# A change to a kernel

A Trainium2 kernel in Tile. Each change is traced through the code before it is run; then its result is given, and at the end why.

## The inputs

From the reference program:

~~~python
kernel_name = 'mk_recurrent_d2_jaxref_r8_923da4'
~~~

The reference program's inputs, by name, type and shape:

~~~text
L0_attn_x: float32 [16, 256, 128]
L0_attn_conv_w: float32 [128, 1, 4]
L0_attn_conv_b: float32 [128]
L0_attn_W_r: float32 [128, 128]
L0_attn_b_r: float32 [128]
L0_attn_W_i: float32 [128, 128]
L0_attn_b_i: float32 [128]
L0_attn_log_a: float32 [128]
L0_attn_W_out: float32 [128, 128]
L0_attn_gamma: float32 [128]
L0_ffn_ln1_g: float32 [128]
L0_ffn_ln1_b: float32 [128]
L0_ffn_w_qkv: float32 [128, 384]
L0_ffn_b_qkv: float32 [384]
L0_ffn_w_o: float32 [128, 128]
L0_ffn_b_o: float32 [128]
L0_ffn_ln2_g: float32 [128]
L0_ffn_ln2_b: float32 [128]
L0_ffn_gate_w: float32 [128, 8]
L0_ffn_gate_b: float32 [8]
L0_ffn_W1: float32 [8, 128, 512]
L0_ffn_b1: float32 [8, 512]
L0_ffn_W2: float32 [8, 512, 128]
L0_ffn_b2: float32 [8, 128]
L1_attn_qkv_w: float32 [384, 128]
L1_attn_q_norm_w: float32 [8]
L1_attn_q_norm_b: float32 [8]
L1_attn_k_norm_w: float32 [8]
L1_attn_k_norm_b: float32 [8]
L1_attn_proj_w: float32 [128, 128]
L1_attn_proj_b: float32 [128]
L1_ffn_w_gate: float32 [352, 128]
L1_ffn_w_up: float32 [352, 128]
L1_ffn_w_down: float32 [128, 352]
~~~

## The kernel

This version passes the check below. Parts that the changes do not touch are left out, as marked.

~~~python
from contextlib import ExitStack
import numpy as np
import concourse.bass as bass
import concourse.tile as tile
from concourse import mybir
from concourse._compat import with_exitstack
from concourse.masks import make_identity, make_upper_triangular
F32 = mybir.dt.float32
F32R = mybir.dt.float32r
U32 = mybir.dt.uint32
I32 = mybir.dt.int32
AF = mybir.ActivationFunctionType
# ... lines 13 to 16 left out
P = 128
D = 128
B = 16
L = 256
NTOK = B * L
TB = 512
SEQS = [1, 1] + [2] * 6 + [1, 1]
# ... lines 24 to 29 left out
E = 8
DFF = 512
NFC = DFF // P
GTILES = [2 * n // P + E - 1 for n in GTOK]
MAXT = max(GTILES)
NXN, NX2, NX1, NON, NVX = 4, 2, 2, 3, 4
# ... lines 36 to 41 left out
V_QNW, V_QNB, V_KNW, V_KNB, V_BV = 14, 15, 16, 17, 18
V_B1 = 19
NV = V_B1 + E * NFC
R_GAMMA, R_BO, R_PB, R_GB, R_IOTA = 0, 128, 256, 384, 392
NR = 400
# ... lines 47 to 52 stand in the diff
    tc: tile.TileContext,
    x: bass.AP,
    vecs: bass.AP,
    rows: bass.AP,
    wmat: bass.AP,
    w1: bass.AP,
    w2: bass.AP,
    b2: bass.AP,
    wgu: bass.AP,
# ... lines 62 to 68 stand in the diff
    p3 = ctx.enter_context(tc.tile_pool(name="p3", bufs=3))
    sm = ctx.enter_context(tc.tile_pool(name="sm", bufs=3))
    dram = ctx.enter_context(tc.tile_pool(name="dram", bufs=1, space=bass.MemoryType.DRAM))
    psum = ctx.enter_context(tc.tile_pool(name="psum", bufs=8, space=bass.MemoryType.PSUM))
# ... lines 73 to 79 stand in the diff
        return ap.rearrange("p (t d) -> p t d", d=D)
    def tok(name, tag, nt, bufs=1):
        return tiles(buf(name, tag, nt * D, bufs))
    def tmp(name, n=TB, dtype=F32):
        return buf(name, "tmp", n, 11, dtype)
    def ttok(name, nt):
        return tiles(tmp(name, nt * D))
    def load_x(i, name):
        nt, _, tb = dims(i)
# ... lines 89 to 124 left out
    def bc(ap, k):
        return ap.unsqueeze(2).to_broadcast([ap.shape[0], ap.shape[1], k])
    def bt(ap, k):
        return ap.unsqueeze(1).to_broadcast([ap.shape[0], k, ap.shape[1]])
# ... lines 129 to 135 left out
    def inv_sqrt(dst, src, mul, eps):
        nc.gpsimd.tensor_scalar(dst, src, mul, eps, ALU.mult, ALU.add)
        nc.gpsimd.tensor_tensor(dst, dst, neghalf.to_broadcast(list(dst.shape)), ALU.pow)
    def normalize(dst, src, eps, name):
        nt = src.shape[1]
        st = sm.tile([P, nt, 6], F32, tag="st", name=f"st_{name}")
        mv = sm.tile([P, nt, 2], F32, tag="mv", name=f"mv_{name}")
        rstd = sm.tile([P, nt], F32, tag="rstd", name=f"rstd_{name}")
        for t in range(nt):
            nc.vector.bn_stats(st[:, t, :], src[:, t, :])
# ... lines 146 to 157 stand in the diff
        for t in range(nt):
            nc.tensor.transpose(pt[:, t * P : (t + 1) * P], src[:, t, :], ident)
        return pt
    def fp4(src, n, name, parts=P, twice=False):
# ... lines 162 to 168 left out
        pin(nc.vector.tensor_reduce(am, blocks(src), AX.X, ALU.max, apply_absolute_value=True))
        nc.vector.tensor_scalar(am, am, 1.0 / 6.0, 2e-12 if twice else 1e-12, ALU.mult, ALU.max)
        nc.vector.tensor_scalar(rs, am, 1.0 + 2.0**-22, None, ALU.mult)
        nc.vector.reciprocal(rs, rs)
# ... lines 173 to 185 stand in the diff
    b2hi = sm.tile([16, D], F32R, tag="b2hi", name="b2hi", bufs=1)
    b2p = cp.tile([16, D], F32R, name="b2p")
    def load_experts():
# ... lines 189 to 198 stand in the diff
    z = v(V_LOGA)
    nc.scalar.activation(la[:, 0:1], z, AF.Abs)
    nc.scalar.activation(la[:, 0:1], la[:, 0:1], AF.Exp, scale=-1.0)
    nc.vector.tensor_scalar(la[:, 1:2], la[:, 0:1], 1.0, None, ALU.add)
    nc.vector.tensor_scalar(la[:, 2:3], la[:, 1:2], 1.0, None, ALU.subtract)
    nc.vector.tensor_sub(la[:, 2:3], la[:, 0:1], la[:, 2:3])
    nc.vector.reciprocal(la[:, 3:4], la[:, 1:2])
    nc.vector.tensor_mul(la[:, 2:3], la[:, 2:3], la[:, 3:4])
    nc.scalar.activation(la[:, 4:5], la[:, 1:2], AF.Ln)
# ... lines 208 to 222 left out
    nc.vector.tensor_copy(bvb, v(V_BV).to_broadcast([P, D]))
    pbo = bank("pbo")
# ... lines 225 to 234 left out
    raw_gu = p1.tile([P, 2, 4, D], F32, tag="qk", name="raw_gu")[:88]
    def load_gate():
        for a in range(2):
            wq = yield from fp4(raw_gu[:, a].rearrange("p n k -> p (n k)"), 4 * D, f"wgu{a}", parts=88)
            pt = bank(f"ptw{a}")
# ... lines 240 to 244 left out
        raw_d = p1.tile([P, I1], F32, tag="qk", name="raw_d")
        nc.gpsimd.dma_start(out=raw_d, in_=wdn)
        wq = yield from fp4(raw_d, I1, "wdn")
        pt = bank("ptwd")
# ... lines 249 to 251 left out
    vxs = [cp.tile([P, TB // P, H * 24], F32, name=f"vx{k}") for k in range(NVX)]
# ... lines 253 to 256 left out
    qds = [dram.tile([4, P, TB], F32, name=f"qd{k}") for k in range(4)]
    kds = [dram.tile([4, P, TB], F32, name=f"kd{k}") for k in range(4)]
    def fill_operands(ds):
# ... lines 260 to 262 left out
        for d in ds:
            for src in (zero, one)[: 1 + (any(d is k for k in kds))]:
                pin(
                    nc.sync.dma_start(
                        out=d.rearrange("j (g r) t -> r (j g) t", g=4)[KS : KS + src.shape[0]],
# ... lines 268 to 274 left out
    def fill_slots():
        zero = tmp("zeros")
        nc.gpsimd.memset(zero, 0.0)
        for k in range(2):
            n = GTOK[k] * E * D // P
            have = 0
            for end in (n, E * max(GTOK[k::2]) * D // P):
                if end > have:
                    dst = hsl[k][have * P // D : end * P // D].rearrange("(p n) d -> p (n d)", p=P)
# ... lines 284 to 298 stand in the diff
        nt, ns, tb = dims(i)
        xn = xns[i]
        pt = transposed(xn, f"x{i}")
        ptv = pt.rearrange("p (s l) -> p s l", s=ns)
        xT = tmp(f"xT{i}", tb)
        xTv = xT.rearrange("p (s l) -> p s l", s=ns)
        nc.scalar.copy(xT, pt)
# ... lines 306 to 317 stand in the diff
            nc.tensor.matmul(pg, wm[:, w0 : w0 + P], xc, start=True, stop=True)
            gt = tmp(f"gate_{nm}{i}", tb)
            nc.scalar.activation(gt, pg, AF.Tanh, bias=sv[:, k : k + 1], scale=0.5)
# ... lines 321 to 340 stand in the diff
                po[:, t, :], hs[:, t * P : (t + 1) * P], wm[:, W_OUT : W_OUT + P], start=True, stop=True
            )
        sq = ttok(f"sq{i}", nt)
        ms = sm.tile([P, 4], F32, tag="ms", name=f"ms{i}")[:, :nt]
# ... lines 345 to 351 stand in the diff
                s0[:, t, :],
                po[:, t, :],
                ms[:, t : t + 1],
                row[:, R_GAMMA : R_GAMMA + D],
                ALU.mult,
# ... lines 357 to 363 stand in the diff
        for nm, (hi, lo), d, order in (
            ("Q", parts[0], qds[2 * lay + i % 2], (0, 0, 1)),
            ("K", parts[1], kds[2 * lay + i % 2], (0, 1, 0)),
        ):
# ... lines 368 to 385 stand in the diff
        yield from normalize(hp, xn, 1e-5, f"b{i}")
# ... lines 387 to 393 stand in the diff
            nc.tensor.matmul(
                pq, wm[:, W_QKV + k * P : W_QKV + (k + 1) * P], hT, start=True, stop=True
            )
            hi = tmp(f"{nm}hi{i}", tb, F32R)
            lo = tmp(f"{nm}lo{i}", tb, F32R)
# ... lines 399 to 407 stand in the diff
                pv[:, t, :],
                hT[:, t * P : (t + 1) * P],
                wm[:, W_QKV + 2 * P : W_QKV + 3 * P],
                start=True,
                stop=True,
            )
        nc.scalar.copy(
# ... lines 415 to 423 stand in the diff
        for jp in range(2):
            for qc in range(2):
                for g in range(4):
                    r = 32 * g
                    ps = bank(f"ps{nm_}{qc}{jp}{g}").rearrange("p (j k) -> p j k", j=2)
                    for jj in range(2):
                        j = 2 * jp + jj
                        nc.tensor.matmul(
                            ps[:, jj, :],
                            QA[r : r + KS, j, qc * P : (qc + 1) * P],
                            KA[r : r + KS, j, :],
                            start=True,
                            stop=True,
                        )
                    h = 8 * jp + g
# ... lines 439 to 453 stand in the diff
        nmT = sm.tile([2 * H, L], F32R, tag="nmT", name=f"nmT{nm_}", bufs=2)
        nc.scalar.copy(nmT, pn.bitcast(F32))
        nd = dram.tile([2, 4, 4, L], F32, tag="nd", name=f"nd{nm_}", bufs=3)
# ... lines 457 to 466 stand in the diff
        if s == 0:
            ons[lay, i] = tok(f"on{lay}_{i}", "on", dims(i)[0], NON)
        po = bank(f"po{nm_}").rearrange("p (b q) -> p b q", b=2)
        ee = {}
        def weights(h):
            j, r = h // 4, 32 * (h % 4)
            ps = bank(f"pst{nm_}{h}").rearrange("p (c q) -> p c q", c=2)
# ... lines 474 to 481 left out
            ee[h] = p1.tile([P, 2, L], F32, tag="ee", name=f"ee{nm_}{h}", bufs=6)
            nc.scalar.activation(ee[h], ps, AF.Exp)
        def sums(b, jj, kc):
            for gg in range(4):
                h = 8 * b + 2 * gg + jj
                c = 48 * (h // 2) + 16 * jj
                nc.tensor.matmul(
                    po[32 * gg : 32 * gg + 32, b, :],
                    vx[:, 2 * s + kc, c : c + 32],
                    ee[h][:, kc, :],
                    start=(jj == 0 and kc == 0),
                    stop=(jj == 1 and kc == 1),
                )
        for b in range(2):
# ... lines 496 to 511 stand in the diff
                nc.tensor.transpose(pq[:, c, b, :], oTs[:, b, c * P : (c + 1) * P], ident)
        pqv = pq.rearrange("p c b (h m) -> p (c b h) m", m=16)
        rd = sm.tile([P, 2 * H], F32, tag="rd", name=f"rd{nm_}", bufs=2)
        nc.vector.reciprocal(rd, pqv[:, :, DK])
        nc.vector.tensor_tensor(
            ons[lay, i][:, 2 * s : 2 * s + 2, :].rearrange("p t (h d) -> p (t h) d", d=DK),
            pqv[:, :, :DK],
# ... lines 519 to 533 stand in the diff
            nc.tensor.matmul(
                po[:, t, :], oT[:, t * P : (t + 1) * P], wm[:, w0 : w0 + P], start=True, stop=True
            )
        return po
    def finish_0(i):
        nt, ns, tb = dims(i)
        x2 = x2s[i] = tok(f"x2{i}", "x2", nt, NX2)
        padd(x2, xns[i], bt(bo, nt))
# ... lines 542 to 555 stand in the diff
        padd(g1, g1, x1s.pop(i))
        nc.sync.dma_start(
            out=out[o : o + tb, :].rearrange("(t p) d -> p t d", p=P), in_=g1
        )
        tell("out", i)
    def prepare_2(i):
        nt, ns, tb = dims(i)
        g = GROUP[i]
        x2 = x2s.pop(i)
        hp = ttok(f"h2p{i}", nt)
        yield from normalize(hp, x2, 1e-5, f"c{i}")
# ... lines 567 to 573 stand in the diff
                pl[:, t, :], h2T[:, t * P : (t + 1) * P], wm[:, W_GATE : W_GATE + E], start=True, stop=True
# ... lines 575 to 581 stand in the diff
            nc.vector.max(m8[:, t, :], lg[:, t, :])
            nc.vector.max_index(i8[:, t, :], m8[:, t, :], lg[:, t, :])
        top = sm.tile([P, 2, 4], F32, tag="top", name=f"top{i}")[:, :, :nt]
        nc.vector.tensor_copy(top.rearrange("p k t -> p t k"), i8[:, :, 0:2])
# ... lines 586 to 595 left out
        else:
            nc.vector.tensor_copy(sofar[:, 0], counts.pop(g).bitcast(F32))
        for t in range(nt):
            nc.vector.tensor_tensor(
# ... lines 600 to 606 stand in the diff
        nc.tensor.matmul(pe[:, nt], onesr, sofar[:, nt], start=True, stop=True)
        at = sm.tile([P, 5, E], F32, tag="at", name=f"at{i}")[:, : nt + 1]
        nc.vector.tensor_tensor(at[:, :nt], pe[:, :nt], bt(room(g), nt), ALU.add)
        nc.vector.tensor_copy(at[:, nt], pe[:, nt])
        pk = sm.tile([P, 2, 4, E], F32, tag="pk", name=f"pk{i}")[:, :, :nt]
        for k in range(2):
            nc.vector.tensor_tensor(pk[:, k], oh[:, k], at[:, :nt], ALU.mult)
# ... lines 614 to 617 left out
        for t in range(nt):
            for k in range(2):
                put = nc.gpsimd.indirect_dma_start(
                    out=hsl[g % 2][: E * GTOK[g]],
                    out_offset=bass.IndirectOffsetOnAxis(ap=slot[:, k, t : t + 1], axis=0),
                    in_=hp[:, t, :],
                    in_offset=None,
                )
# ... lines 626 to 638 stand in the diff
        routes[i] = oh, pos, gw
        if i == GROUPS[g][-1]:
            assign(g, at[:, nt])
    rooms, jobs, puts = {}, {}, {}
    def room(g):
        n = GTOK[g]
        if n not in rooms:
            rooms[n] = cp.tile([P, E], F32, name=f"room{n}")
            nc.vector.tensor_scalar(rooms[n], row[:, R_IOTA : R_IOTA + E], float(n), None, ALU.mult)
        return rooms[n]
    def assign(g, cnt):
# ... lines 650 to 657 left out
        nc.vector.tensor_scalar(left, tiles_, -float(P), float(GTOK[g]), ALU.mult, ALU.add)
        shift = sm.tile([P, E], F32, tag="shift", name=f"shift{g}", bufs=2)
        nc.vector.scalar_tensor_tensor(shift, base, float(P), room(g), ALU.mult, ALU.subtract)
# ... lines 661 to 667 left out
        nc.vector.scalar_tensor_tensor(rw, num[:, 1 : 1 + n], float(P), rw, ALU.mult, ALU.add)
        at = sm.tile([P, 3, MAXT + 1], I32, tag="job", name=f"job{g}", bufs=2)[:, :, :n]
        nc.vector.tensor_scalar(at[:, 0], rw, float(E * GTOK[g] - P), None, ALU.min)
        nc.vector.tensor_scalar(at[:, 1], ex, float(P), None, ALU.mult)
        nc.vector.tensor_scalar(at[:, 2], ex, float(DFF), None, ALU.mult)
        oh16 = sm.tile([16, MAXT], F32R, tag="oh16", name=f"oh16{g}", bufs=2)[:, :n]
        nc.vector.tensor_scalar(oh16, ex[:16], low[:, 0:1], None, ALU.is_equal)
# ... lines 675 to 678 left out
        for j in range(0, n, 16):
            m = min(16, n - j)
            pr = tmp(f"pr{g}_{j}", m * NFC * E).rearrange("p (j c e) -> p j c e", c=NFC, e=E)
            pmul(
                pr,
                ohe[:, j : j + m].unsqueeze(2).to_broadcast([P, m, NFC, E]),
                b1v.unsqueeze(1).to_broadcast([P, m, NFC, E]),
# ... lines 686 to 692 stand in the diff
            ap, engines=(engine,), min_val=0, max_val=top, skip_runtime_bounds_check_because=clamped
        )[1]
    def experts(g):
        n = GTILES[g]
        job, oh16, bias, _ = jobs[g]
        w1f = w1.rearrange("e p f -> (e p) f")
        w2f = w2s.rearrange("p e c d -> p (e c d)")
        raws, hTs, w1s, hids, offs, wregs = {}, {}, {}, {}, {}, {}
        def load_rows(c):
# ... lines 702 to 704 left out
            raws[c] = hr = tiles(buf(f"hr{g}_{c}", "hr", m * P, 2))
            for q in range(m):
                get = nc.sync.dma_start(out=hr[:, q, :], in_=hsl[g % 2][bass.ds(rr[q], P), :])
                for put in puts[g]:
                    tc.add_manual_dep(get.ins, put, SYNC)
        def load_w1(j):
            w1s[j] = buf(f"w1t{g}_{j}", "w1t", DFF, W1BUFS)
            nc.sync.dma_start(out=w1s[j], in_=w1f[bass.ds(wregs[j // 4][j % 4], P), :])
        def split_rows(c):
            hr = raws.pop(c)
            m = hr.shape[1] * P
            pt = transposed(hr, f"hs{g}_{c}")
            hTs[c] = hT = buf(f"hsT{g}_{c}", "hsT", m, 2)
            nc.scalar.activation(hT, pt, AF.Identity, bias=v(V_LN2B), scale=v(V_LN2G))
            offs[c] = regs(job[0:1, 2, 4 * c : 4 * c + m // P], ENG.PE, (E - 1) * DFF)
# ... lines 720 to 733 stand in the diff
                wt = w1s.pop(j)
                hids[j] = p1.tile([P, NFC, P], F32, tag="hid", name=f"hid{g}_{j}", bufs=3)
                for fc in range(NFC):
                    nc.tensor.matmul(
                        ph[:, fc, :],
                        wt[:, fc * P : (fc + 1) * P],
                        hTs[c][:, q * P : (q + 1) * P],
                        start=True,
                        stop=True,
                    )
                for fc in range(NFC):
# ... lines 745 to 765 stand in the diff
                    po[:, q % 2, :],
                    hid[:, fc, :],
                    w2f[:, bass.ds(offs[c][q] + fc * D, D)],
                    start=False,
# ... lines 770 to 785 stand in the diff
        oh, pos, gw = routes.pop(i)
        shift = jobs[g][3]
        pk = sm.tile([P, 2 * 4, E], F32, tag="pk", name=f"pk2{i}")[:, : 2 * nt]
        for k in range(2):
# ... lines 790 to 800 left out
                    in_=osl[g % 2][: P * GTILES[g]],
                    in_offset=bass.IndirectOffsetOnAxis(ap=row_[:, k, t : t + 1], axis=0),
                )
        xb = load_x(i, "xr")
# ... lines 805 to 811 stand in the diff
            for t in range(nt):
# ... lines 813 to 826 stand in the diff
        xn1 = xn1s[i] = tok(f"xn1{i}", "xn1", nt)
        yield from normalize(xn1, x1, 1e-5, f"d{i}")
        tell("xn1", i)
# ... lines 830 to 837 stand in the diff
        for t in range(nt):
            pq = bank(f"pqkv{i}_{t}")[:, : 3 * D]
            nc.tensor.matmul(
                pq, xnT[:, t * P : (t + 1) * P], wm[:, W_QKV1 : W_QKV1 + 3 * D], start=True, stop=True
            )
            nc.scalar.copy(qk[:, t, :], pq[:, : 2 * D])
            nc.scalar.activation(sqs[t // 2][:, t % 2], pq[:, : 2 * D], AF.Square)
            nc.scalar.copy(
# ... lines 846 to 856 stand in the diff
                sq.rearrange("p t (h d) -> p (t h) d", d=DK),
                AX.X,
# ... lines 859 to 877 stand in the diff
        nc.vector.tensor_reduce(km, kf.rearrange("p (s l) -> p s l", s=ns), AX.X, ALU.add)
        nc.vector.tensor_scalar(km, km, 1.0 / L, None, ALU.mult)
        for s in range(ns):
            sl = slice(s * L, (s + 1) * L)
# ... lines 882 to 885 left out
    def feed_forward(i):
        nt, ns, tb = dims(i)
        xn1 = xn1s.pop(i)
        xq = yield from fp4(xn1.rearrange("p t d -> p (t d)"), tb, f"x{i}")
        tell("xq", i)
# ... lines 891 to 897 stand in the diff
            hh = p1.tile([P, 2, I1], F32, tag="hh", name=f"hh{i}_{t2}")
            for tt in range(2):
                t = 2 * t2 + tt
                pu = [bank(f"pu{i}_{t}{a}")[:, :I1] for a in range(2)]
                for a in range(2):
                    nc.tensor.matmul(
                        pu[a],
                        xqT[:, t * P : (t + 1) * P],
                        wguT[:, a * I1 : (a + 1) * I1],
                        start=True,
# ... lines 908 to 917 stand in the diff
                pt = bank(f"pth{i}_{t}")[:, : 3 * P].rearrange("p (c q) -> p c q", c=3)
                hqT = p1.tile([P, 3, P], F32, tag="hqT", name=f"hqT{i}_{t}", bufs=2)
                for c, (k0, kn) in enumerate(CH):
# ... lines 921 to 975 stand in the diff
        (lay, i) for n in range(NBLK + AHEAD) for lay, i in ((0, n), (1, n - AHEAD)) if 0 <= i < NBLK
    ]
    units = [(lay, i, s) for lay, i in order for s in range(SEQS[i])]
    spawn(chain(*(largest(*u) for u in units)))
# ... lines 980 to 995 stand in the diff
    def loaded(lay, i):
        return [("ops", lay, i, SEQS[i] - 1)] if 0 <= i < NBLK else []
    for i in range(NBLK):
        seqs = range(SEQS[i])
        g = GROUP[i]
        spawn(
            prepare_0(i),
            prio=2,
            keys=after("s0", i - NXN) + loaded(0, i - 2) + ([("qk", 0, i - 1)] if i else []),
        )
        spawn(recurrence(i), prio=1, keys=after("s0", i - 1) + [("ops", 0, i, 0)])
        spawn(
            prepare_2(i),
            prio=2,
            keys=after("h2", i - 1) + ([("moe", g - 2)] if g > 1 else []) + [("x2", i), ("fill", g % 2)],
        )
        spawn(finish_0(i), prio=2, keys=after("h2", i - NX2) + [("on", 0, i, s) for s in seqs])
        spawn(add_gate(i), prio=1, keys=after("out", i - NX1) + after("x1", i - 1) + [("moe", g), ("s0", i)])
        spawn(prepare_1(i), prio=2, keys=after("xq", i - 1) + loaded(1, i - 2) + [("x1", i)])
        spawn(
            feed_forward(i), prio=2, keys=after("g1", i - 1) + [("xn1", i), ("qk", 1, i), ("gate",)]
        )
        spawn(finish_1(i), prio=2, keys=[("g1", i)] + [("on", 1, i, s) for s in seqs])
    fill_operands(qds[:1] + kds[:1])
    spawn(load_rest(), keys=[("ops", 0, 0, 0)])
# ... lines 1021 to 1027 stand in the diff
    n = {k: np.asarray(a) for k, a in inputs.items()}
    l0 = {k[8:]: a for k, a in n.items() if k.startswith("L0_attn_")}
    f0 = {k[7:]: a for k, a in n.items() if k.startswith("L0_ffn_")}
    l1 = {k[8:]: a for k, a in n.items() if k.startswith("L1_attn_")}
    f1 = {k[7:]: a for k, a in n.items() if k.startswith("L1_ffn_")}
    shape = l0["x"].shape
    def col(a):
        return a.reshape(-1, 1)
    vecs = np.concatenate(
        [
# ... lines 1038 to 1048 left out
            col(np.tile(l1["q_norm_w"], H)),
            col(np.tile(l1["q_norm_b"], H)),
            col(np.tile(l1["k_norm_w"], H)),
            col(np.tile(l1["k_norm_b"], H)),
# ... lines 1053 to 1057 left out
    rows = np.concatenate(
        [l0["gamma"], f0["b_o"], l1["proj_b"], f0["gate_b"], np.arange(E, dtype=np.float32)]
    )
    wmat = np.concatenate(
# ... lines 1062 to 1073 left out
    arrays = {
# ... lines 1075 to 1081 left out
        "wgu": np.concatenate([f1["w_gate"], f1["w_up"]], axis=0),
        "wdn": f1["w_down"],
    }
    arrays = {f"in_{k}": np.ascontiguousarray(a) for k, a in arrays.items()}
    nc = bacc.Bacc("TRN2", target_bir_lowering=False, num_devices=1)
    args = [nc.dram_tensor(k, a.shape, F32, kind="ExternalInput").ap() for k, a in arrays.items()]
    args.append(nc.dram_tensor("out_x", (NTOK, D), F32, kind="ExternalOutput").ap())
    with tile.TileContext(nc) as tc:
        recurrent_block_kernel(tc, *args)
    r = run_bass_kernel_spmd(nc, [arrays], core_ids=[0])
    return r.results[0]["out_x"].reshape(shape)
~~~

## The check

Each version is built for the chip and then run in the instruction-level simulator with its race detector on. The run must end, and the outputs must be finite and agree with the reference within bounds. A version can fail by a data race, a semaphore race, a deadlock, NaN or inf, wrong values, a read of memory that it has not written, or a refusal by the build. The simulator fills memory that was never written with NaN and refuses most reads of bytes that still belong to an earlier tile. Tile gives a tile its slot at its first write; tiles of one tag take their slots in the order in which the code first writes them, while other ready work may be reordered; a deadlock over slots is found when the kernel is built.

## Change 1, to the kernel above

~~~diff
--- before.py
+++ after.py
@@ -47,6 +47,126 @@
 W_R, W_I, W_OUT, W_QKV, W_O, W_QKV1, W_P1, W_GATE = 0, 128, 256, 384, 768, 896, 1280, 1408
 NW = 1416
 KS, KST = 24, 26
+class Model:
+    ENGINES = ("tensor", "vector", "scalar", "gpsimd", "sync")
+    def __init__(self, nc):
+        self.nc = nc
+        self.free = dict.fromkeys(self.ENGINES, 0.0)
+        self.ready = {}
+        self.banks = [0.0] * 8
+        self.bank = {}
+        self.table = None
+        self.done = {}
+        self.tasks = []
+        self.now = self.last = 0.0
+    def __getattr__(self, name):
+        if name not in self.ENGINES:
+            return getattr(self.nc, name)
+        model, eng = self, getattr(self.nc, name)
+        class Engine:
+            def __getattr__(self, op):
+                f = getattr(eng, op)
+                def call(*args, **kwargs):
+                    model.account(name, op, args, kwargs)
+                    return f(*args, **kwargs)
+                return call if callable(f) else f
+        return Engine()
+    @staticmethod
+    def place(ap):
+        return getattr(getattr(ap, "tensor", ap), "name", None)
+    def take_bank(self, ap):
+        at = min(self.banks)
+        k = self.bank[self.place(ap)] = self.banks.index(at)
+        self.ready[self.place(ap)] = (at, "bank")
+        self.banks[k] = float("inf")
+        return ap
+    def account(self, name, op, args, kwargs):
+        aps = [a for a in (*args, *kwargs.values()) if hasattr(a, "shape")]
+        if not aps:
+            return
+        out = [a for a in (kwargs.get("out", aps[0]), kwargs.get("accum_out")) if a is not None]
+        n = max([float(np.prod(a.shape[1:])) for a in aps if len(a.shape) > 1] or [1.0])
+        start = max(self.free[name], self.now)
+        for a in aps:
+            at, by = self.ready.get(self.place(a), (0.0, name))
+            start = max(start, at + (0.06 if by != name else 0.0))
+        by, late = name, 0.0
+        if "dma" in op:
+            by, late = "dma", 2.0 + float(np.prod(aps[0].shape)) * 4 / 300e3
+            took = 0.05 if name == "scalar" else 0.5
+            if name == "gpsimd":
+                took = 1.04
+        elif name == "tensor":
+            n = float(np.prod(out[0].shape[1:]))
+            wide = op == "matmul" and args[1].dtype == F32
+            took = n * 4.18e-4 * (4 if wide else 2)
+            if op == "matmul" and not wide and n == 512:
+                took /= 2
+            if op == "matmul" and args[1].shape[-1] == 32:
+                took *= 0.28
+            if op == "matmul" and args[1].shape[0] < 32:
+                took *= 0.5
+        elif name == "vector":
+            took = 0.07 + n * (6.25e-3 if op == "reciprocal" else 1.04e-3)
+            if op in ("tensor_copy", "tensor_scalar"):
+                took = 0.07 + n * 0.53e-3
+        elif name == "scalar":
+            took = 0.06 + n * 0.82e-3
+            if op == "activation":
+                took += 0.09
+                table = {AF.Exp: 0, AF.Tanh: 0, AF.Sqrt: 1, AF.Ln: 2}.get(args[2])
+                if table is not None and table != self.table:
+                    took, self.table = took + 1.3, table
+        else:
+            took = 0.1 + n * 2.2e-3
+            if args and args[-1] == ALU.pow:
+                took = 0.3 + n * 0.165
+        end = self.free[name] = start + took
+        for a in out:
+            self.ready[self.place(a)] = (end + late, by)
+        self.last = max(self.last, end + late)
+        if name != "tensor":
+            for a in aps:
+                if self.place(a) in self.bank:
+                    self.banks[self.bank[self.place(a)]] = end
+    def tell(self, *key):
+        self.done[key] = self.last
+    def at(self, w):
+        if isinstance(w, tuple):
+            return self.done.get(w)
+        if w == "bank":
+            return min(self.banks)
+        if isinstance(w, str):
+            return self.free[w] - LEAD
+        if isinstance(w, float):
+            return w
+        return self.ready.get(self.place(w), (0.0,))[0]
+    def spawn(self, gen, keys=(), prio=0, then=None):
+        self.tasks.append([gen, list(keys), prio, then])
+    def run(self):
+        while self.tasks:
+            best = None
+            self.now = max(self.now, self.free["tensor"])
+            for t in self.tasks:
+                at = [self.at(w) for w in t[1]]
+                if None in at:
+                    continue
+                at = max(at, default=0.0)
+                key = (max(at, self.now), -t[2], at)
+                if best is None or key < best[0]:
+                    best = (key, t)
+            assert best is not None, [t[1] for t in self.tasks]
+            self.now = best[0][0]
+            t = best[1]
+            self.last = self.now
+            try:
+                wait = next(t[0])
+                t[1] = [self.last] if wait is None else wait
+            except StopIteration:
+                self.tasks.remove(t)
+                if t[3]:
+                    self.tell(*t[3])
+LEAD = 1.2
 @with_exitstack
 def recurrent_block_kernel(
     ctx: ExitStack,
@@ -62,7 +182,7 @@
     wdn: bass.AP,
     out: bass.AP,
 ):
-    nc = tc.nc
+    model = nc = Model(tc.nc)
     cp = ctx.enter_context(tc.tile_pool(name="cp", bufs=1))
     p1 = ctx.enter_context(tc.tile_pool(name="p1", bufs=1))
     p2 = ctx.enter_context(tc.tile_pool(name="p2", bufs=2))
@@ -73,7 +193,7 @@
     def dims(i):
         return SEQS[i] * L // P, SEQS[i], SEQS[i] * L
     def bank(name, n=TB):
-        return psum.tile([P, TB], F32, tag="bank", name=name)[:, :n]
+        return model.take_bank(psum.tile([P, TB], F32, tag="bank", name=name))[:, :n]
     def buf(name, tag, n, bufs=1, dtype=F32):
         return p1.tile([P, TB], dtype, tag=tag, name=name, bufs=bufs)[:, :n]
     def tiles(ap):
@@ -146,12 +266,12 @@
         for t in range(nt):
             nc.vector.bn_aggr(mv[:, t, :], st[:, t, :])
         inv_sqrt(rstd, mv[:, :, 1], 1.0, eps)
-        yield 0.0, 3.8
+        yield
         for t in range(nt):
             nc.vector.tensor_scalar(
                 dst[:, t, :], src[:, t, :], mv[:, t, 0:1], rstd[:, t : t + 1], ALU.subtract, ALU.mult
             )
-        yield 0.0, 1.8
+        yield
     def transposed(src, name):
         nt = src.shape[1]
         pt = bank(f"pt_{name}", nt * P)
@@ -173,13 +293,13 @@
         if twice:
             nc.vector.tensor_scalar(am, am, 0.5, None, ALU.mult)
         pmul(blocks(y), blocks(src), bc(rs, 16))
-        yield 0.0, 2.0 + n / 300
+        yield
         nc.vector.tensor_scalar(g.bitcast(U32), y.bitcast(U32), EXPO, None, ALU.bitwise_and)
         nc.vector.tensor_scalar(g, g, 1.0, 1.5 * 2.0**22, ALU.max, ALU.mult)
         padd(y, y, g)
         psub(y, y, g)
         pmul(blocks(y), blocks(y), bc(am, 16))
-        yield 0.0, 1.5 + n / 120
+        yield
         return y
     w2s = cp.tile([P, E, NFC, D], F32, name="w2s")
     b2raw = sm.tile([16, D], F32, tag="b2raw", name="b2raw", bufs=1)
@@ -189,10 +309,10 @@
         for e in range(0, E, 4):
             src = w2[e : e + 4].rearrange("e (c p) d -> p e c d", p=P)
             pin(nc.sync.dma_start(out=w2s[:, e : e + 4], in_=src))
-            yield 0.0, 0.0
+            yield
         for k in range(2):
             pin(nc.sync.dma_start(out=b2raw[E * k : E * k + E], in_=b2))
-        yield 0.0, 4.0
+        yield
         pin(nc.vector.tensor_copy(b2hi, b2raw))
         nc.vector.scalar_tensor_tensor(b2p, b2hi.bitcast(F32), low[:, 1:2], b2raw, ALU.mult, ALU.add)
     la = cp.tile([P, 6], F32, name="la")
@@ -284,15 +404,12 @@
                     m = (end - have) // TB
                     nc.gpsimd.dma_start(out=dst.rearrange("p (m c) -> p m c", m=m), in_=bt(zero, m))
                     have = end
-                    yield 0.0, 0.0
+                    yield
     def load_rest():
         yield from load_experts()
         fill_operands(qds[1:] + kds[1:])
         pin(nc.sync.dma_start(out=raw_gu, in_=wgu.rearrange("(a n p) k -> p a n k", p=88, a=2)))
-    done = {}
-    clock = [0.0]
-    def tell(*key, after=0.0):
-        done[key] = clock[0] + after
+    tell, spawn = model.tell, model.spawn
     xns, s0s, x2s, x1s, xn1s, s1s, g1s = {}, {}, {}, {}, {}, {}, {}
     ops, ons, routes, counts = {}, {}, {}, {}
     def recurrence(i):
@@ -306,12 +423,12 @@
         xc = tmp(f"xc{i}", tb)
         xcv = xc.rearrange("p (s l) -> p s l", s=ns)
         nc.scalar.activation(xcv, ptv, AF.Identity, bias=v(V_CONVB), scale=v(V_CONVW + 3))
-        yield 0.45, 2.0
+        yield
         for j in range(1, 4):
             nc.vector.scalar_tensor_tensor(
                 xcv[:, :, j:], xTv[:, :, : L - j], v(V_CONVW + 3 - j), xcv[:, :, j:], ALU.mult, ALU.add
             )
-        yield 0.0, 2.5
+        yield
         gates = []
         for k, (w0, nm) in enumerate(((W_R, "r"), (W_I, "i"))):
             pg = bank(f"pg{nm}{i}", tb)
@@ -321,20 +438,20 @@
             gates.append(gt)
         a, inp = gates
         nc.scalar.activation(a, a, AF.Exp, bias=c4, scale=c4)
-        yield 1.8, 4.5
+        yield
         nc.vector.scalar_tensor_tensor(inp, inp, 1.0, xc, ALU.add, ALU.mult)
         bs = tmp(f"bs{i}", tb)
         nc.vector.scalar_tensor_tensor(bs, a, -1.0, a, ALU.mult, ALU.mult)
         nc.vector.tensor_scalar(bs, bs, 1.0, 0.0, ALU.add, ALU.max)
-        yield 0.0, 2.5
+        yield
         nc.scalar.activation(bs, bs, AF.Sqrt, scale=0.25)
         pmul(bs, bs, inp)
-        yield 0.0, 4.0
+        yield
         hs = tmp(f"hs{i}", tb)
         for s in range(ns):
             sl = slice(s * L, (s + 1) * L)
             nc.vector.tensor_tensor_scan(hs[:, sl], a[:, sl], bs[:, sl], 0.0, ALU.mult, ALU.add)
-        yield 0.0, 1.5
+        yield
         po = bank(f"pout{i}", tb).rearrange("p (t d) -> p t d", t=nt)
         for t in range(nt):
             nc.tensor.matmul(
@@ -345,7 +462,7 @@
         for t in range(nt):
             nc.scalar.activation(sq[:, t, :], po[:, t, :], AF.Square, accum_out=ms[:, t : t + 1])
         inv_sqrt(ms, ms, 1.0 / D, 1e-6)
-        yield 0.9, 4.5
+        yield
         s0 = ttok(f"s0{i}", nt)
         for t in range(nt):
             nc.vector.scalar_tensor_tensor(
@@ -357,7 +474,7 @@
                 ALU.mult,
             )
         nc.sync.dma_start(out=s0d[i].rearrange("(t p) d -> p t d", p=P), in_=s0)
-        tell("s0", i, after=3.0)
+        tell("s0", i)
     def gather(key, parts):
         lay, i = key
         nt, ns, tb = dims(i)
@@ -368,18 +485,18 @@
             dv = d.rearrange("j (g r) t -> (j g) r t", g=4)
             for t, o in enumerate(order):
                 nc.sync.dma_start(out=dv[:, 8 * t : 8 * t + 8, :tb], in_=(hi, lo)[o].bitcast(F32))
-        tell("qk", lay, i, after=8.0)
+        tell("qk", lay, i)
     def load_operands(lay, i, s):
         for nm, ds in (("Q", qds), ("K", kds)):
             A = p1.tile([P, 4, L], F32R, tag=f"{nm}A", name=f"{nm}A{lay}_{i}_{s}", bufs=3)
             d = ds[2 * lay + i % 2][:, :, s * L : (s + 1) * L]
             nc.sync.dma_start(out=A.bitcast(F32), in_=d.rearrange("j r t -> r j t"))
             ops.setdefault((lay, i, s), []).append(A)
-        tell("ops", lay, i, s, after=6.0)
+        tell("ops", lay, i, s)
     def prepare_0(i):
         nt, ns, tb = dims(i)
         xb = load_x(i, "xa") if i else xb0
-        yield 0.0, 4.0
+        yield
         xn = xns[i] = tok(f"xn{i}", "xn", nt, NXN)
         yield from normalize(xn, xb, 1e-5, f"a{i}")
         hp = ttok(f"hp{i}", nt)
@@ -387,7 +504,7 @@
         pt = transposed(hp, f"h{i}")
         hT = tmp(f"hT{i}", tb)
         nc.scalar.activation(hT, pt, AF.Identity, bias=v(V_LN1B), scale=v(V_LN1G))
-        yield 0.45, 2.0
+        yield
         parts = []
         for k, (nm, b) in enumerate((("q", sv[:, 2:3]), ("k", v(V_BK)))):
             pq = bank(f"p{nm}{i}", tb)
@@ -399,9 +516,9 @@
             nc.scalar.activation(hi, pq, AF.Identity, bias=b)
             nc.vector.scalar_tensor_tensor(lo, pq, b, hi.bitcast(F32), ALU.add, ALU.subtract)
             parts.append((hi, lo))
-            yield 0.9, 1.0
+            yield
         gather((0, i), parts)
-        yield ("v", order.index((0, i)) - NVX)
+        yield [("v", order.index((0, i)) - NVX)]
         pv = bank(f"pv{i}", tb).rearrange("p (t d) -> p t d", t=nt)
         for t in range(nt):
             nc.tensor.matmul(
@@ -415,9 +532,9 @@
             vxs[order.index((0, i)) % NVX][:, :nt].rearrange("p t (n a c) -> p (t n) a c", a=3, c=16)[:, :, 0::2, :DK],
             pv.rearrange("p t (n a d) -> p (t n) a d", a=2, d=DK),
         )
-        yield 0.9, 1.0
+        yield
     def largest(lay, i, s):
-        yield ("ops", lay, i, s)
+        yield [("ops", lay, i, s)]
         nm_ = f"{lay}_{i}_{s}"
         QA, KA = ops[lay, i, s]
         nm = sm.tile([P, 2, H], F32, tag="nm", name=f"nm{nm_}", bufs=2)
@@ -439,15 +556,15 @@
                     nc.vector.tensor_reduce(
                         nm[:, qc, h : h + 5 : 4], ps, AX.X, ALU.max, negate=True
                     )
-                    yield 0.23, S_PACE
-        spawn(hand_over(lay, i, s, nm), prio=2)
+                    yield ["vector", "bank"]
+        spawn(hand_over(lay, i, s, nm), prio=2, keys=[nm])
     def hand_over(lay, i, s, nm):
         nm_ = f"{lay}_{i}_{s}"
         QA = ops[lay, i, s][0]
         nms = sm.tile([P, 2, 2, H], F32R, tag="nms", name=f"nms{nm_}", bufs=2)
         nc.vector.tensor_copy(nms[:, :, 0], nm)
         nc.vector.tensor_tensor(nms[:, :, 1], nm, nms[:, :, 0].bitcast(F32), ALU.subtract)
-        yield 0.0, 1.0
+        yield
         pn = bank(f"pn{nm_}").bitcast(F32R)[: 2 * H, :L]
         for qc in range(2):
             nc.tensor.transpose(pn[:, qc * P : (qc + 1) * P], nms[:, qc], identr)
@@ -457,10 +574,10 @@
         nc.sync.dma_start(out=nd.rearrange("a j g t -> (a j g) t"), in_=nmT.bitcast(F32))
         for a in range(2):
             nc.sync.dma_start(out=QA.bitcast(F32)[KS + a : P : 32], in_=nd[a].rearrange("j g t -> g j t"))
-        tell("m", lay, i, s, after=7.0)
-        yield 0.2, 0.0
+        tell("m", lay, i, s)
+        yield
     def weigh(lay, i, s):
-        yield ("m", lay, i, s)
+        yield [("m", lay, i, s)]
         nm_ = f"{lay}_{i}_{s}"
         QA, KA = ops[lay, i, s]
         vx = vxs[order.index((lay, i)) % NVX]
@@ -496,16 +613,17 @@
             for jj in range(2):
                 for gg in range(4):
                     weights(8 * b + 2 * gg + jj)
-                    yield 0.23, W_PACE
+                    yield ["scalar", "bank"]
                 for kc in range(2):
+                    yield [ee[h] for h in ee]
                     sums(b, jj, kc)
-                    yield 0.5, 0.5
+                yield ["bank"]
         tell("w", lay, i, s)
         if s == SEQS[i] - 1:
             tell("v", order.index((lay, i)))
         oTs = p1.tile([P, 2, L], F32, tag="oTs", name=f"oTs{nm_}")
         nc.scalar.copy(oTs, po)
-        yield 0.0, 1.3
+        yield
         pq = bank(f"pqn{nm_}").rearrange("p (c b m) -> p c b m", c=2, b=2)
         for c in range(2):
             for b in range(2):
@@ -519,15 +637,15 @@
             bc(rd, DK),
             ALU.mult,
         )
-        tell("on", lay, i, s, after=2.0)
-        yield 0.45, 0.0
+        tell("on", lay, i, s)
+        yield
     def project(lay, i):
         nt, ns, tb = dims(i)
         on = ons.pop((lay, i))
         pt = transposed(on, f"o{lay}_{i}")
         oT = tmp(f"oT{lay}_{i}", tb)
         nc.scalar.copy(oT, pt)
-        yield 0.45, 1.7
+        yield
         po = bank(f"pwo{lay}_{i}", tb).rearrange("p (t d) -> p t d", t=nt)
         w0 = (W_O, W_P1)[lay]
         for t in range(nt):
@@ -542,14 +660,14 @@
         po = yield from project(0, i)
         nc.vector.tensor_tensor(x2, po, x2, ALU.add)
         nc.sync.dma_start(out=x2d[i].rearrange("(t p) d -> p t d", p=P), in_=x2)
-        tell("x2", i, after=2.0)
-        yield 0.9, 0.0
+        tell("x2", i)
+        yield
     def finish_1(i):
         nt, ns, tb = dims(i)
         s1 = ttok(f"s1{i}", nt)
         po = yield from project(1, i)
         nc.vector.tensor_tensor(s1, po, bt(row[:, R_PB : R_PB + D], nt), ALU.add)
-        yield 0.9, 0.0
+        yield
         g1 = g1s.pop(i)
         pmul(g1, g1, s1)
         o = sum(SEQS[:i]) * L
@@ -567,7 +685,7 @@
         pt = transposed(hp, f"h2{i}")
         h2T = tmp(f"h2T{i}", tb)
         nc.scalar.activation(h2T, pt, AF.Identity, bias=v(V_LN2B), scale=v(V_LN2G))
-        yield 0.45, 1.8
+        yield
         pl = bank(f"pl{i}", tb)[:, : nt * E].rearrange("p (t e) -> p t e", t=nt)
         for t in range(nt):
             nc.tensor.matmul(
@@ -575,7 +693,7 @@
             )
         lg = sm.tile([P, 4, E], F32, tag="lg", name=f"lg{i}")[:, :nt]
         nc.vector.tensor_tensor(lg, pl, bt(row[:, R_GB : R_GB + E], nt), ALU.add)
-        yield 0.4, 1.0
+        yield
         m8 = sm.tile([P, 4, 8], F32, tag="m8", name=f"m8{i}")[:, :nt]
         i8 = sm.tile([P, 4, 8], U32, tag="i8", name=f"i8{i}")[:, :nt]
         for t in range(nt):
@@ -600,7 +718,7 @@
                 sofar[:, t + 1], sofar[:, t].bitcast(F32), mine[:, t].bitcast(F32), ALU.add
             )
         counts[g] = sofar[:, nt]
-        yield 0.0, 4.0
+        yield
         pe = bank(f"pe{i}")[:, : (nt + 1) * E].rearrange("p (t e) -> p t e", t=nt + 1)
         nc.tensor.matmul(pe[:, :nt], trir, mine, start=True, stop=False)
         nc.tensor.matmul(pe[:, :nt], onesr, sofar[:, :nt], start=False, stop=True)
@@ -626,13 +744,13 @@
                 tc.declare_no_dep(put.ins, group=f"puts{g}", reason="rows of their own")
                 tc.add_to_no_dep_group(f"puts{g}", put.ins)
                 puts.setdefault(g, []).append(put.ins.name)
-        tell("h2", i, after=3.0 + 2.1 * nt)
-        yield 0.2, 1.5
+        tell("h2", i)
+        yield
         gw = sm.tile([P, 2, 4], F32, tag="gw", name=f"gw{i}", bufs=NBLK)[:, :, :nt]
         e2 = sm.tile([P, 4], F32, tag="e2", name=f"e2{i}")[:, :nt]
         nc.vector.tensor_tensor(e2, m8[:, :, 1], m8[:, :, 0], ALU.subtract)
         nc.scalar.activation(e2, e2, AF.Exp)
-        yield 0.0, 1.0
+        yield
         nc.vector.tensor_scalar(gw[:, 1, :], e2, 1.0, None, ALU.add)
         nc.vector.reciprocal(gw[:, 0, :], gw[:, 1, :])
         nc.vector.tensor_tensor(gw[:, 1, :], gw[:, 0, :], e2, ALU.mult)
@@ -686,7 +804,7 @@
             )
             nc.vector.tensor_reduce(bias[:, j : j + m], pr, AX.X, ALU.add)
         jobs[g] = at, oh16, bias, shift
-        tell("grp", g, after=5.0)
+        tell("grp", g)
     clamped = "computed on the chip from counts that cannot exceed the rooms"
     def regs(ap, engine, top):
         return nc.values_load_multi_w_load_instructions(
@@ -720,14 +838,14 @@
         load_rows(0)
         for j in range(min(n, 2)):
             load_w1(j)
-        yield 0.0, 3.5
+        yield [raws[0]]
         split_rows(0)
         if n > 4:
             load_rows(1)
-        yield 0.45, 2.5
         for j in range(n + LAG):
+            c, q = j // 4, j % 4
             if j < n:
-                c, q = j // 4, j % 4
+                yield [hTs[c], w1s[j], "scalar", "bank"]
                 if j + 2 < n:
                     load_w1(j + 2)
                 ph = bank(f"ph{g}_{j}").rearrange("p (c s) -> p c s", c=NFC)
@@ -745,21 +863,22 @@
                     nc.scalar.activation(
                         hids[j][:, fc, :], ph[:, fc, :], AF.Relu, bias=bias[:, j, fc : fc + 1]
                     )
-                yield 0.85, 0.85
                 if q == 1 and 4 * c + 4 < n:
+                    yield [raws[c + 1], "bank"]
                     split_rows(c + 1)
-                    yield 0.45, 0.45
                 if q == 2 and 4 * c + 8 < n:
                     load_rows(c + 2)
-            jj = j - LAG
-            if jj < 0:
+            j -= LAG
+            if j < 0:
                 continue
-            c, q = jj // 4, jj % 4
+            c, q = j // 4, j % 4
+            m = min(4, n - 4 * c)
+            hid = hids.pop(j)
+            yield [hid, "bank"]
             if q % 2 == 0:
-                po = bank(f"pm{g}_{jj}")[:, : 2 * D].rearrange("p (t d) -> p t d", t=2)
-            hid = hids.pop(jj)
+                po = bank(f"pm{g}_{j}")[:, : 2 * D].rearrange("p (t d) -> p t d", t=2)
             nc.tensor.matmul(
-                po[:, q % 2, :], oh16[:, jj : jj + 1].to_broadcast([16, P]), b2p, start=True, stop=False
+                po[:, q % 2, :], oh16[:, j : j + 1].to_broadcast([16, P]), b2p, start=True, stop=False
             )
             for fc in range(NFC):
                 nc.tensor.matmul(
@@ -770,16 +889,14 @@
                     stop=(fc == NFC - 1),
                 )
             if q == 0:
-                m = min(4, n - jj)
                 ost = tiles(buf(f"ost{g}_{c}", "ost", m * P, 2))
-            if q % 2 or jj == n - 1:
+            if q % 2 or j == n - 1:
                 k = q % 2 + 1
                 nc.scalar.copy(ost[:, q + 1 - k : q + 1], po[:, :k])
             if q == m - 1:
                 dst = osl[g % 2][4 * c * P : (4 * c + m) * P]
                 nc.scalar.dma_start(out=dst.rearrange("(q p) d -> p q d", p=P), in_=ost)
-            yield 0.9, 0.9
-        tell("moe", g, after=4.0)
+        tell("moe", g)
     def add_gate(i):
         nt, ns, tb = dims(i)
         g = GROUP[i]
@@ -805,7 +922,7 @@
         x2, s0 = ttok(f"x2r{i}", nt), ttok(f"s0r{i}", nt)
         nc.sync.dma_start(out=x2, in_=x2d[i].rearrange("(t p) d -> p t d", p=P))
         nc.sync.dma_start(out=s0, in_=s0d[i].rearrange("(t p) d -> p t d", p=P))
-        yield 0.0, 3.0 + 2.1 * nt
+        yield
         g0 = ttok(f"g0{i}", nt)
         th = ttok(f"th{i}", nt)
         for k, src in enumerate((x2, g0)):
@@ -813,14 +930,14 @@
                 nc.vector.scalar_tensor_tensor(
                     g0[:, t, :], oo[:, k, t, :], gw[:, k, t : t + 1], src[:, t, :], ALU.mult, ALU.add
                 )
-        yield 0.0, 1.5
+        yield
         nc.scalar.activation(th, g0, AF.Tanh, scale=0.5)
-        yield 0.0, 1.2
+        yield
         nc.vector.scalar_tensor_tensor(g0, th, 1.0, g0, ALU.add, ALU.mult)
         nc.vector.tensor_tensor(g0, g0, s0, ALU.mult)
         x1 = x1s[i] = tok(f"x1{i}", "x1", nt, NX1)
         nc.vector.tensor_tensor(x1, g0, xb, ALU.add)
-        tell("x1", i, after=2.0)
+        tell("x1", i)
     def prepare_1(i):
         nt, ns, tb = dims(i)
         x1 = x1s[i]
@@ -830,8 +947,8 @@
         pt = transposed(xn1, f"y{i}")
         xnT = tmp(f"xnT{i}", tb)
         nc.scalar.copy(xnT, pt)
-        yield 0.45, 1.8
-        yield ("v", order.index((1, i)) - NVX)
+        yield
+        yield [("v", order.index((1, i)) - NVX)]
         qk = p1.tile([P, 4, 2 * D], F32, tag="qk", name=f"qk{i}")[:, :nt]
         vx = vxs[order.index((1, i)) % NVX].rearrange("p t (n c) -> p t n c", c=48)
         sqs = [tmp(f"sqk{i}{t2}").rearrange("p (t c) -> p t c", t=2) for t2 in range(nt // 2)]
@@ -846,11 +963,11 @@
                 vx[:, t].rearrange("p n (a c) -> p n a c", a=3)[:, :, 0::2, :DK],
                 pq[:, 2 * D :].rearrange("p (n a d) -> p n a d", a=2, d=DK),
             )
-            yield 0.66, 0.66
+            yield
         nh = nt * 2 * H
         qkh = qk.rearrange("p t (h d) -> p (t h) d", d=DK)
         va = sm.tile([P, 8 * H], F32, tag="va", name=f"va{i}", bufs=1)[:, :nh]
-        yield 0.0, 1.0
+        yield
         for t2, sq in enumerate(sqs):
             nc.vector.tensor_reduce(
                 va[:, t2 * 4 * H : (t2 + 1) * 4 * H],
@@ -859,19 +976,19 @@
                 ALU.add,
             )
         nc.vector.tensor_scalar(va, va, 1.0 / DK, 1e-5, ALU.mult, ALU.add)
-        yield 0.0, 2.0
+        yield
         nc.scalar.activation(va, va, AF.Sqrt)
-        yield 0.0, 2.5
+        yield
         nc.vector.reciprocal(va, va)
         nc.vector.tensor_tensor(qkh, qkh, bc(va, DK), ALU.mult)
-        yield 0.0, 2.8
+        yield
         qf, kf = tmp(f"qf{i}", tb), tmp(f"kf{i}", tb)
         tl = {nm: tmp(f"{nm}1{i}", tb, F32R) for nm in ("qhi", "qlo", "khi", "klo")}
         pt = transposed(qk[:, :, :D], f"q{i}")
         nc.scalar.activation(qf, pt, AF.Identity, bias=sv[:, 4:5], scale=sv[:, 3:4])
         pt = transposed(qk[:, :, D:], f"k{i}")
         nc.scalar.activation(kf, pt, AF.Identity, bias=v(V_KNB), scale=v(V_KNW))
-        yield 0.9, 2.5
+        yield
         nc.vector.tensor_copy(tl["qhi"], qf)
         nc.vector.tensor_tensor(tl["qlo"], qf, tl["qhi"].bitcast(F32), ALU.subtract)
         km = sm.tile([P, 2], F32, tag="km", name=f"km{i}")[:, :ns]
@@ -891,7 +1008,7 @@
         pt = transposed(xq.rearrange("p (t d) -> p t d", t=nt), f"xq{i}")
         xqT = tmp(f"xqT{i}", tb)
         nc.scalar.copy(xqT, pt)
-        yield 0.45, 1.8
+        yield
         g1 = g1s[i] = tok(f"g1{i}", "g1", nt)
         pd = bank(f"pd{i}", tb).rearrange("p (t d) -> p t d", t=nt)
         for t2 in range(nt // 2):
@@ -908,10 +1025,10 @@
                         stop=True,
                     )
                 nc.scalar.activation(hh[:, tt, :], pu[0], AF.Tanh, scale=0.5)
-                yield 1.2, 1.5
+                yield
                 nc.vector.scalar_tensor_tensor(hh[:, tt, :], hh[:, tt, :], 1.0, pu[0], ALU.add, ALU.mult)
                 nc.vector.tensor_tensor(hh[:, tt, :], hh[:, tt, :], pu[1], ALU.mult)
-                yield 0.0, 1.0
+                yield
             hq = yield from fp4(hh.rearrange("p t f -> p (t f)"), 2 * I1, f"h{i}_{t2}", twice=True)
             for tt in range(2):
                 t = 2 * t2 + tt
@@ -921,55 +1038,25 @@
                     nc.tensor.transpose(pt[:kn, c, :], hq[:, tt * I1 + k0 : tt * I1 + k0 + kn], ident)
                 nc.scalar.copy(hqT[:, 0:2, :], pt[:, 0:2, :])
                 nc.scalar.copy(hqT[: CH[2][1], 2, :], pt[: CH[2][1], 2, :])
-                yield 0.35, 1.6
+                yield
                 for c, (k0, kn) in enumerate(CH):
                     nc.tensor.matmul(
                         pd[:, t, :], hqT[:kn, c, :], wdT[:kn, c, :], start=(c == 0), stop=(c == 2)
                     )
-                yield 0.66, 0.0
+                yield
         if i:
-            yield ("out", i - 1)
+            yield [("out", i - 1)]
         th = ttok(f"th1{i}", nt)
         nc.scalar.activation(th, pd, AF.Tanh, scale=0.5)
-        yield 0.0, 1.2
+        yield
         nc.vector.scalar_tensor_tensor(g1, th, 1.0, pd, ALU.add, ALU.mult)
-        tell("g1", i, after=1.0)
+        tell("g1", i)
     LAG, OOBUFS, W1BUFS = 2, 1, 4
     onesf = cp.tile([P, E], F32, name="onesf")
     nc.gpsimd.memset(onesf, 1.0)
-    tasks = []
-    def spawn(gen, prio=0, after=0.0, keys=(), then=None):
-        tasks.append([prio, clock[0] + after, gen, list(keys), then])
-    def run():
-        while tasks:
-            best = None
-            for t in tasks:
-                if any(k not in done for k in t[3]):
-                    continue
-                ready = max([t[1]] + [done[k] for k in t[3]])
-                key = (max(ready, clock[0]), -t[0], ready)
-                if best is None or key < best[0]:
-                    best = (key, t)
-            assert best is not None, [t[3] for t in tasks]
-            t = best[1]
-            clock[0] = best[0][0]
-            t[3] = []
-            try:
-                part = next(t[2])
-            except StopIteration:
-                tasks.remove(t)
-                if t[4]:
-                    tell(*t[4])
-                continue
-            if isinstance(part[0], str):
-                t[1], t[3] = clock[0], [part]
-            else:
-                t[1] = clock[0] + part[1]
-                clock[0] += part[0]
     def chain(*gens):
         for g in gens:
             yield from g
-    S_PACE, W_PACE = 0.65, 0.55
     for k in range(NVX):
         tell("v", -1 - k)
     order = [
@@ -980,16 +1067,16 @@
     spawn(chain(*(weigh(*u) for u in units)), prio=1)
     def expert_lane():
         for g in range(len(GROUPS)):
-            yield ("grp", g)
+            yield [("grp", g)]
             yield from experts(g)
     spawn(expert_lane(), prio=-1)
     def load_lane():
         for n, u in enumerate(units):
-            yield ("qk", *u[:2])
+            yield [("qk", *u[:2])]
             if n >= 3:
-                yield ("w", *units[n - 3])
+                yield [("w", *units[n - 3])]
             load_operands(*u)
-            yield 0.0, 0.0
+            yield
     spawn(load_lane(), prio=2)
     def after(what, i, *more):
         return [(what, i, *more)] if 0 <= i < NBLK else []
@@ -1021,7 +1108,7 @@
     spawn(chain(fill_slots()), keys=[("ops", 0, 0, 0)], then=("fill", 0))
     spawn(chain(), keys=[("fill", 0)], then=("fill", 1))
     spawn(load_gate(), keys=[("x2", 0)], then=("gate",))
-    run()
+    model.run()
 def kernel(**inputs):
     import concourse.bacc as bacc
     from concourse.bass_utils import run_bass_kernel_spmd
~~~

### Trace

1. Hunks in order.
 - A class `Model` is added: per-engine times, `ready` by tensor name, eight modelled banks, `tell`, `spawn`, `run`. `LEAD = 1.2`.
 - `model = nc = Model(tc.nc)`: every engine call in the kernel goes through a proxy.
 - `bank()` wraps the PSUM tile (tag `bank`, 8 slots) in `take_bank`.
 - In `normalize`, `fp4`, `load_experts`, `fill_slots`, `recurrence`, `prepare_*`, `project`, `finish_*`, `add_gate` and `feed_forward`, pairs such as `yield 0.0, 3.8` become a bare `yield`. `tell(..., after=...)` loses its delay.
 - Key waits become lists: `yield [("v", ...)]`, `[("ops", ...)]`, `[("m", ...)]`, `[("grp", g)]`, `[("qk", ...)]`, `[("w", ...)]`, `[("out", ...)]`.
 - `largest` waits on `["vector", "bank"]`, and `hand_over` is spawned with `keys=[nm]`.
 - `weigh` waits on `["scalar", "bank"]` and on `[ee[h] for h in ee]` before each `sums`.
 - `experts` has new waits, and `jj` is replaced by `j -= LAG`.
 - The old `tasks`, `spawn`, `run`, `clock`, `done`, `S_PACE` and `W_PACE` go.

2. Does the proxy change any instruction? `call` ends in `return f(*args, **kwargs)`, so operands and results are untouched. `put.ins` and `get.ins` still reach the real objects. `values_load_multi_w_load_instructions` is not in `ENGINES`, so `getattr(self.nc, name)` serves it. No new operand reaches the chip; what changes is the order in which instructions are emitted.

3. Can `account` raise? For `nc.tensor.matmul(pg, wm[...], xc, ...)` it reads `args[1].dtype`, and `args[1]` is the stationary operand in all printed calls. For `transpose` the tests short-circuit on `op == "matmul"`. For `activation`, `args[2]` is `AF.Exp` or the like, positional in all printed calls. For `gpsimd.memset(zero, 0.0)`, `args[-1] == ALU.pow` is false. DMAs with keywords have `aps[0]` as `out`, and offset objects are only kept if they have a `shape`. The indirect gather whose head is left out is not guessed at. `n` is forced to float and `took` is float.

4. Waits: does `at` take each kind? A tuple goes to `done.get`, with None skipping the task. "bank" goes to `min(self.banks)`, "vector" to `free - LEAD`, a float to itself, and a tile to `ready.get(..., (0.0,))[0]`. A bare `yield` stores `[self.last]`, a float. Each printed key wait is a list, so a tuple is never iterated as strings. `("v", -1 - k)` is told four times before the first `run`, so `prepare_0(0)` with index 0-4 = -4 finds its key.

5. Are logical orderings lost? The removed numbers were delays only. All keys remain: `("w", *units[n-3])` guards the 3 `QA`/`KA` slots, `("v", idx - NVX)` guards the four `vxs`, `("moe", g-2)` guards `hsl`, and `("fill", g % 2)` stays. `("ops")` is still told after `load_operands` and `("m")` after the `QA` DMAs are emitted. Data order between instructions is drawn by the framework from tile accesses, and `add_manual_dep(get.ins, put, SYNC)` still ties `hsl` reads to `puts[g]`. The puts for a group are all emitted before its `assign` tells `grp`. No race follows from reordered emission.

6. `experts` by hand, n=11, LAG=2. j=0: `hTs[0]` was set by `split_rows(0)` and `w1s[0]` by the prologue; `load_w1(2)`; `ph`, `hids[0]`; then j=-2, continue. j=1: q=1 and 4<11, so wait on `raws[1]` (loaded since n>4), then `split_rows(1)`. j=2: `load_rows(2)` as 8<11; then j becomes 0, c=q=0, m=4, `hids.pop(0)`, `po` taken, `ost` made. j=3: j becomes 1, q=1, copy k=2. j=5 (before the shift): c=1, q=1, 8<11, `raws[2]` exists, split. j=12 (last trip): no first half, j becomes 10, c=2, q=2, m=min(4,3)=3, `po` taken as q is even, j==n-1 gives k=1, q==m-1 stores 3 tiles. The `for` rebinds j, so the subtraction does not leak. At most three `hid` are live against bufs=3. `w1t` peaks at three live (j, j+1, j+2) against 4. This agrees with the old indices.

7. `weigh`: four `ee` per jj round, then the kc=0 and kc=1 sums. At b=0, jj=1 four more are written; six slots hold two fresh, and the rest reuse slots read by sums already emitted. `ee` still lists old heads, whose names only return older times. Another task may emit between kc=0 and kc=1. Does that break `start=(jj == 0 and kc == 0)`? By the Trainium skill's page on PSUM, the bits are cleared per bank and quadrant; `po` owns its bank throughout, so other tasks' matmuls clear other banks. b=1 follows b=0 in the same bank: a start there clears bits of b=0 columns that are complete, and data stay.

8. Model banks all infinite? `take_bank` stores inf until a non-tensor access. If eight were open, `min` would be inf and the times would saturate, yet keys still compare and tasks still run. That hurts order only. If a tile and its slices carried different names the inf would persist; `place` takes `.tensor.name` for both.

9. Real PSUM slots across yields: `pout` 1 (Square, then the s0 product), `po` of `weigh` 1, `pd` 1, `pu` 2, `pm` 1. `recurrence` is serial by `s0`, `feed_forward` by `g1`, and `weigh`/`experts` are single lanes. The sum is 6. Others take and read a bank within one step (`pt`, `pq`, `ph`, `ps`, `pn`). Six plus one transient is below 8 on any interleaving.

10. `tmp` has 11 slots. Held at yields: `recurrence` about 3 (`xc`, two gates), `prepare_0` up to 5 (`hT`, two hi, two lo), `add_gate` up to 4 (`xr`, `s0`, `g0`, `th`), `prepare_1` up to 3 (`xnT`, two of `sqs`), then `qf`, `kf` and four of `tl` in its last step, `prepare_2` 2, `feed_forward` 1 or more. If all peaked together, 11 would be exceeded and tiles first written in code order could block one another. Nothing printed bounds this except timing, in the old runner as in the new. The new waits keep stages apart by modelled completion, of the same size as the old numbers (2 us DMA latency, fractions to a few us per step), and priorities are kept. `x1` comes only after `moe`, so `prepare_1(i)` and early `prepare_0` need not coincide. Also `prepare_1` holds its peak over one step: after `qf`/`kf` only one `yield` precedes the splits. This does not close by counting; it stays the main risk.

11. Small tags: `mv`/`rstd` have 3 slots; normalizing tasks are one each of `prepare_0` (by `qk`), `prepare_2` (by `h2`) and `prepare_1` (by `xq`), so 3. `nm` has 2: `hand_over` is prio 2 and ready when `nm` is, ahead of most of the next unit's 16 steps. `qk` has 1: `raw_gu` and `raw_d` are used by `load_gate` from `x2,0`, while `prepare_1(0)` needs `moe 0`, a whole expert pass later.

12. Leftover names: `clock`, `done`, `S_PACE`, `W_PACE` and `after=` appear in no printed line after the change. `run` cannot hit its assert, as the key graph is unchanged.

13. Weighing: arithmetic, regions and dependency keys are as before, and only emission order moves. The riskiest new thing is the interleaving over the 11 `tmp` slots, a possible but unproven deadlock. PSUM is closed by the count in step 9. The forecast is a pass, with deadlock at the build as the main alternative.

Verdict before the run: it passes the check (chance of passing: 66 in 100).

### Result

The version produced NaN or inf.

~~~text
NonfiniteError: qd1_164 has 32768 nan elements, 25%
~~~

## Trying a fix

The message says that 32768 elements, 25%, are NaN in `qd1_164`, which is `qds[1]`. `load_operands(0, 1, 0)` reads a `[4, 128, 256]` slice, 131072 elements. `gather` writes `KS` = 24 rows of each 32; the other 8 are the 25%. Only `fill_operands(qds[1:] + kds[1:])` writes those, in `load_rest` behind `load_experts`. Its former waits were 0, 0 and 4.0; the bare `yield` lines now wait for modelled DMA completion, about 5.5 us for each half of `w2`. The priority 2 load lane, keyed on `("qk", 0, 1)` alone, is emitted first, so no write precedes the read. A key can order the fill before later loads; restoring a delay would leave it to timing. `load_gate` and `expert_lane` likewise read what `load_rest` writes, without a key.

~~~diff
--- before.py
+++ after.py
@@ -407,6 +407,7 @@
                     yield
     def load_rest():
+        fill_operands(qds[1:] + kds[1:])
+        tell("rows")
         yield from load_experts()
-        fill_operands(qds[1:] + kds[1:])
         pin(nc.sync.dma_start(out=raw_gu, in_=wgu.rearrange("(a n p) k -> p a n k", p=88, a=2)))
     tell, spawn = model.tell, model.spawn
@@ -1068,10 +1069,10 @@
     def expert_lane():
         for g in range(len(GROUPS)):
-            yield [("grp", g)]
+            yield [("grp", g), ("rest",)]
             yield from experts(g)
     spawn(expert_lane(), prio=-1)
     def load_lane():
         for n, u in enumerate(units):
-            yield [("qk", *u[:2])]
+            yield [("qk", *u[:2])] + ([("rows",)] if n else [])
             if n >= 3:
                 yield [("w", *units[n - 3])]
@@ -1105,8 +1106,8 @@
         spawn(finish_1(i), prio=2, keys=[("g1", i)] + [("on", 1, i, s) for s in seqs])
     fill_operands(qds[:1] + kds[:1])
-    spawn(load_rest(), keys=[("ops", 0, 0, 0)])
+    spawn(load_rest(), prio=2, keys=[("ops", 0, 0, 0)], then=("rest",))
     spawn(chain(fill_slots()), keys=[("ops", 0, 0, 0)], then=("fill", 0))
     spawn(chain(), keys=[("fill", 0)], then=("fill", 1))
-    spawn(load_gate(), keys=[("x2", 0)], then=("gate",))
+    spawn(load_gate(), keys=[("x2", 0), ("rest",)], then=("gate",))
     model.run()
 def kernel(**inputs):
~~~

Unit 0 uses only `qds[0]` and `kds[0]`, filled before the run, and tells the key that starts `load_rest`; every later load then waits for `("rows",)`. The new keys form no cycle, since `load_rest` needs nothing else. `w2s`, `b2p` and `raw_gu` are now also written before their readers are emitted. What remains is the changed interleaving over the 11 `tmp` slots, which the first fault may have hidden and no printed count bounds. Chance of passing: 73 in 100.

The patched version passed the check.

The pass confirms that the read of `qds[1]` came before its fill. It was not run on a chip. The `("rows",)` key cures the fault. The move ahead of `load_experts()`, `prio=2` and the two `("rest",)` keys were not tested alone; they give up some freedom of emission order. "about 5.5 us for each half" leaves out the 0.5 us of issue: the model waits about 6.0 us. The first fault could not have hidden a deadlock over the `tmp` slots either: such a deadlock is found at the build, and the failing version was built. That the fill covers all 8 rows of each group, and that block 1 of layer 0 is the second unit loaded, rest on left-out lines (the shapes of `zero` and `one`, and the value of `AHEAD`); the count and the name in the message agree with both.

## Why change 1 failed

Unless the kernel removes the dependency (`declare_no_dep`), Tile orders a write and a read of the same memory in the order in which they are emitted, so a write emitted after a read cannot feed it. Before the change, modelled delays held that order: the yields of `prepare_0(1)` and `tell("qk", ..., after=8.0)`, against `tell("ops", ..., after=6.0)` and the yields of `load_experts`.

A chip has no NaN fill, but the read would still get stale DRAM. The K rows' ones come only from this fill, while `hand_over` puts the maxima in the matching Q rows. So harm is likely (not run; the matmul in `weights` is not printed).

The trace in hindsight. Step 5 went wrong in what it drew from "The removed numbers were delays only. All keys remain". Both sentences are true, but taking them to mean that no ordering is lost assumed that every producer and consumer pair had a key. No step visited the pair `fill_operands(qds[1:] + kds[1:])` and `load_operands`. The claim that the framework draws the order from tile accesses puts a write before its read only where the write is emitted before the read.

The evidence was printed: `spawn(load_rest(), keys=[("ops", 0, 0, 0)])` at default priority 0, `spawn(load_lane(), prio=2)`, and a run key of `(max(at, self.now), -t[2], at)` that prefers the higher priority when both are ready.

Step 10 is also wrong that the new waits are "of the same size as the old numbers". After each `w2` load, `yield 0.0, 0.0` became a wait for the modelled end of the DMA, about 0.5 + 2.0 + 262144 * 4 / 300e3 = 6.0 us, which delays the fill. Step 13 ranked a slot deadlock as the main risk; the failing version was built and ran as far as the NaN, and the patched version passed with the new waits in place.

To carry over. When a change replaces the timing or priorities of a scheduler that emits the program, list the pairs of a write and a later read in different tasks, one-time fills included, and check that a key or the fixed order of emission (as for `qds[0]`, filled before the run), not a delay, puts each write before its read.
